# A change to a kernel

A Trainium2 kernel in raw Bass. Each change is traced through the code before it is run; then its result is given, and at the end why.

## The inputs

From the reference program:

~~~python
kernel_name = 'mk_gnn_resnorm_d4_gnn_r8_5fb842'
~~~

The reference program's inputs, by name, type and shape:

~~~text
x: float32 [12500, 64]
src: int32 [200000]
dst: int32 [200000]
edge_attr_16: float32 [200000, 16]
edge_attr_2: float32 [200000, 2]
L0_gnn_W_fc: float32 [64, 64]
L0_gnn_W_attn: float32 [1, 386]
L0_gnn_W_edge: float32 [2, 2]
L0_gnn_W_e2n: float32 [64, 2]
L0_gnn_W_m1: float32 [64, 64]
L0_gnn_W_m2: float32 [64, 64]
L2_gnn_W_att1: float32 [144, 144]
L2_gnn_b_att1: float32 [144]
L2_gnn_W_att2: float32 [1, 144]
L2_gnn_b_att2: float32 [1]
L2_gnn_W_lin: float32 [64, 64]
L2_gnn_b_lin: float32 [64]
L2_gnn_W_ih: float32 [192, 64]
L2_gnn_b_ih: float32 [192]
L2_gnn_W_hh: float32 [192, 64]
L2_gnn_b_hh: float32 [192]
L3_gnn_W: float32 [1, 128]
L3_gnn_b: float32 [1]
~~~

## The kernel

This version passes the check below. Parts that the changes do not touch are left out, as marked.

~~~python
from contextlib import ExitStack
import concourse.bass as bass
from concourse import mybir
F32 = mybir.dt.float32
BF16 = mybir.dt.bfloat16
I32 = mybir.dt.int32
ALU = mybir.AluOpType
ACT = mybir.ActivationFunctionType
AX = mybir.AxisListType.X
P = 128
NODES, D = 12500, 64
EDGES = 200000
# ... lines 13 to 18 stand in the diff
W = 1568
NQ = P * W
SPECIAL = NQ
ZROW = NQ + P
ROWS = NQ + 2 * P
SEEDS = NQ + NB * P
RING = 8
HC = 16
HSTEPS = EK // HC
CUT = 2.0 ** 120
SLOPE = 0.01
EPS = 1e-5
E2, E16 = 2, 16
RE = E16 + 2
H1 = 2 * D + E16
K3 = 3
TW = D + 2
SRC_BITS = 14
EID_BITS = 18
LOW_KEY = 512
PAD_D = (NODES + LOW_KEY) << SRC_BITS
FOLD = 8128
PAD_S = (((NODES + 96) << EID_BITS) & 0xFFFFFFFF) ^ 0x80000000
PAD_S_MINUS = (PAD_S ^ 0x80000000) - (1 << 32)
def later(s, k):
    return s >= k if isinstance(s, int) else True
class Turns:
    def __init__(self, sems, k):
        self.sems, self.k, self.n = sems, k, 0
    def numbers(self, n):
        self.n += n
        return range(self.n - n, self.n)
    def of(self, i):
        return self.sems[i % len(self.sems)]
    def done(self, i):
        return self.of(i), (i // len(self.sems) + 1) * self.k
class Stage:
    def __init__(self, sem, k, base=0):
# ... lines 57 to 64 left out
    def link(self, eng, ins):
        self.n += 1
        ins.then_inc(self.sem, 1)
        eng.wait_ge(self.sem, self.n)
# ... lines 69 to 93 left out
def build(nc, A, out):
    V, PE, AC, GP = nc.vector, nc.tensor, nc.scalar, nc.gpsimd
    with ExitStack() as top:
# ... lines 97 to 107 left out
        def dram(name, shape, dt=F32):
            return nc.dram_tensor(name, shape, dt).ap()
        sid = dram("sid", (N2,), I32)
        dsrc = dram("dsrc", (N2,), I32)
        node = {k: dram(f"node_{k}", (1 + N2,)) for k in "ds"}
# ... lines 113 to 129 left out
        node0 = {k: sbt(top, f"node0_{k}", [P, 1], I32) for k in "ds"}
        first_end = {k: sbt(top, f"first_end_{k}", [P, 1], I32) for k in "ds"}
        through = {k: sbt(top, f"through_{k}", [P, 1]) for k in "ds"}
        seed_at = {k: sbt(top, f"seed_at_{k}", [P, NB], I32) for k in "ds"}
        end_at = {k: sbt(top, f"end_at_{k}", [P, NB], I32) for k in "ds"}
# ... lines 135 to 138 left out
        e2_all = e2_raw[0:EP, :].rearrange("p (k e) -> p k e", e=E2)
# ... lines 140 to 144 left out
        loaded = sem("loaded")
# ... lines 146 to 148 left out
        late_ids = sbt(top, "late_ids", [P, 64], I32)
        alone_wide = sbt(top, "alone_wide", [P, P], I32)
        alone_slim = sbt(top, "alone_slim", [P, P], I32)
# ... lines 152 to 158 left out
        now, prior = work[:, 0:W], work[:, W:2 * W]
        powers = work[:].rearrange("p (v b t f) -> p v b t f", v=2, b=CHUNK, t=2)
        before = sbt(layer0, "before", [P, P])
# ... lines 162 to 165 left out
        spot_i = sbt(layer0, "spot_i", [P, 2, NB], I32)
# ... lines 167 to 176 left out
        keys = {k: sbt(setup, f"key_{k}", [EP, EK], I32) for k in "ds"}
        eid = sbt(setup, "eid", [EP, EK], I32)
        sign_i = sbt(setup, "sign_i", [P, 8], I32)
        sign = sbt(setup, "sign", [P, 8])
        area = sbt(setup, "area", [P, 2 * NB * D])
        part_of = lambda at, n: area[:, at:at + n]
        key = [part_of(i * TC, TC) for i in range(2)]
        load_e = [part_of((2 + E2 * i) * TC, E2 * TC).rearrange("p (e c) -> p e c", e=E2) for i in range(2)]
        swap = banks[:, 2 * 512:4 * 512].bitcast(I32)
# ... lines 186 to 219 left out
        def address_bit(j):
            if in_rows(j):
                return j - FREE + 4
            return j + ROW_TOP if j < FREE - ROW_TOP else j - (FREE - ROW_TOP)
        def way_bit(k, j):
            if in_rows(j):
                return address_bit(k) if k < LEVELS else None
            return address_bit(k) if k < FREE else None
# ... lines 228 to 231 left out
        def pairs(a, k, j):
            c, d = address_bit(j), way_bit(k, j)
# ... lines 234 to 244 left out
        def in_pairs(a, j):
            v = a.rearrange("p (x j l) -> p x j l", j=2, l=1 << address_bit(j))
            return [(v[:, :, 0, :], v[:, :, 1, :], True)]
        def swap_views(k, j):
            c, d = address_bit(j), way_bit(k, j)
# ... lines 250 to 259 left out
        def halves(a, j):
            v = a.rearrange("p e (x j l) -> p e x j l", j=2, l=1 << address_bit(j))
# ... lines 262 to 288 left out
        def sort_vector(dve, o, loads, meanwhile):
            s = sorting[o]
            n_words = 1 + E2 * bool(loads)
            for e in PLAN:
                n, k, j, side = e["n"], e["k"], e["j"], e["side"]
                if e["signs"] is not None:
                    V.tensor_scalar(key[1 - e["signs"]][:], key[e["signs"]][:], sign[:, 0:1], None,
# ... lines 296 to 301 left out
                a, b = key[side][:], key[1 - side][:]
# ... lines 303 to 321 left out
                if loads:
                    low = 1 << address_bit(j)
                    (ins_m if by_mask else ins_).then_inc(s["swap"], 1)
                    dve.wait_ge(s["swap"], n + 1)
                    if by_mask:
                        dve.wait_ge(s["copied"], copies_until(n) + 2)
                        key_was, key_to = (key[i].rearrange("p (x j l) -> p x j l", j=2, l=low) for i in (side, 1 - side))
# ... lines 329 to 348 left out
        def sort_tensor(pe, o, loads, meanwhile):
            s = sorting[o]
            n_words = 1 + E2 * bool(loads)
            used = 0
            for e in PLAN:
                if e["move"] is None:
                    for i in between(o, e["n"] - 1):
                        meanwhile(i)
                    continue
                i, want, side, ops = e["move"]
                pe.wait_ge(s["stage"], ops)
                words = [key[side]] + ([loads[e["load_from"]][:, w, :] for w in range(E2)] if loads else [])
                for w, a in enumerate(words):
                    for q in range(4):
                        bank = ps[4 + used % 4]
                        if used >= 4:
                            pe.wait_ge(s["kept"], used - 3)
                        for c in range(4):
                            f = 4 * q + c
                            from_ = a[:, f * P:(f + 1) * P] if want == "columns" else \
                                a.rearrange("p (r c) -> p c r", c=TC // P)[:, f, :]
                            mm = PE.matmul(bank[:, c * P:(c + 1) * P], from_, ident[:], start=True, stop=True,
                                           is_transpose=True, skip_group_check=True)
                        mm.then_inc(s["flipped"], 1)
                        used += 1
                    steps = between(o, e["n"] - 1)
                    for i in steps[w:] if w == n_words - 1 else steps[w:w + 1]:
                        meanwhile(i)
            pe.wait_ge(s["kept"], used)
        def sort_scalar(act, o, loads):
            s = sorting[o]
            used = 0
            for e in PLAN:
                n, k, j = e["n"], e["k"], e["j"]
                if e["move"] is not None:
                    i, want, side, ops = e["move"]
                    for w, to in enumerate([key[1 - side]] + ([loads[1 - e["load_from"]][:, w, :] for w in range(E2)]
                                                              if loads else [])):
                        for q in range(4):
                            act.wait_ge(s["flipped"], used + 1)
                            bank = ps[4 + used % 4]
                            o_ = to[:, q * 512:(q + 1) * 512]
                            if want == "columns":
                                o_ = to.rearrange("p (r c) -> p c r", c=TC // P)[:, 4 * q:4 * q + 4, :]
                                bank = bank.rearrange("p (c r) -> p c r", r=P)
                            if loads and w == 0 and want == "rows" and k < LEVELS:
                                ins = AC.activation(o_, bank, ACT.Copy, scale=sign[:, k - FREE:k - FREE + 1])
                            else:
                                ins = AC.copy(o_, bank)
                            ins.then_inc(s["kept"], 1)
                            used += 1
                if loads:
                    if e["move"] is not None:
                        act.wait_ge(s["kept"], used)
                    elif e["ops"] > 1:
                        act.wait_ge(s["stage"], e["ops"] - 1)
                    if not (in_rows(j) and j == k - 1):
                        low = 1 << address_bit(j)
                        AC.copy(swap.bitcast(F32).rearrange("p (x l) -> p x l", l=low),
                                key[e["side"]].rearrange("p (x j l) -> p x j l", j=2, l=low)[:, :, 1, :]
                                ).then_inc(s["copied"], 1)
                        AC.copy(key[1 - e["side"]][:], key[e["side"]][:]).then_inc(s["copied"], 1)
                    was, to = halves(loads[e["load_side"]], j), halves(loads[1 - e["load_side"]], j)
                    for i in range(2):
                        AC.copy(to[i], was[i]).then_inc(s["copied"], 1)
        ready = {k: sem(f"ready_{k}") for k in "ds"}
        make = Chain(sem("vector_chain"))
        def setup_gpsimd(pool):
            link = lambda ins: consts.link(pool, ins)
            link(GP.memset(zeros, 0.0))
            link(GP.iota(eid[:], [[1, EK]], base=0, channel_multiplier=EK))
            link(GP.iota(sign_i[:, 0:1], [[0, 1]], base=0, channel_multiplier=1))
            link(GP.memset(ones[:], 1.0))
            link(GP.affine_select(out=ident[:], in_=ones[:], compare_op=ALU.is_equal, fill=0.0, base=0,
                                  pattern=[[-1, P]], channel_multiplier=1))
            link(GP.affine_select(out=before[:], in_=ones[:], compare_op=ALU.is_gt, fill=0.0, base=0,
                                  pattern=[[1, P]], channel_multiplier=-1))
# ... lines 426 to 435 stand in the diff
            sp.wait_ge(padded, 1)
            sp.dma_start(X[0:LASTN, NB - 1, :], A["x"][(NB - 1) * P:, :]).then_inc(x_loaded, 16)
            sp.wait_ge(consts.sem, 1)
            z64 = seeds64[0:NQ, :].rearrange("(p c) f -> p (c f)", p=P)
            for i in range(2 * D):
                sp.dma_start(z64[:, i * (W // 2):(i + 1) * (W // 2)], zeros).then_inc(zeroed, 16)
            z1 = seeds1[0:NQ, :].rearrange("(p c) f -> p (c f)", p=P)
            for i in range(2):
                sp.dma_start(z1[:, i * (W // 2):(i + 1) * (W // 2)], zeros[:, 0:W // 2]).then_inc(zeroed, 16)
            for l in range(4):
                sp.dma_start(sums[l][NQ:, :].rearrange("(p c) f -> p (c f)", p=P),
                             zeros[:, 0:2 * RW[l]]).then_inc(zeroed, 16)
            sp.wait_ge(minus, 1)
            for k in "ds":
                sp.dma_start(node[k][None, 0:1], sign[0:1, 7:8]).then_inc(zeroed, 16)
            sp.wait_ge(zs["kept"].sem, Z_GROUPS)
            sp.dma_start(table[0].rearrange("(b p) w -> p b w", p=P), Z).then_inc(stored, 16)
            sp.wait_ge(zeroed, 16 * N_ZERO)
            sp.wait_ge(stored, 16)
        minus = sem("minus")
# ... lines 456 to 474 stand in the diff
            link(V.scalar_tensor_tensor(a, b, EID_BITS, eid[:], ALU.logical_shift_left, ALU.bitwise_or))
            link(V.tensor_scalar(b, a, 31, -1, ALU.arith_shift_right, ALU.bitwise_xor))
            link(V.scalar_tensor_tensor(ways(a, 0), ways(b, 0), -2147483648, ways(a, 0), ALU.bitwise_or, ALU.bitwise_xor))
            link(V.scalar_tensor_tensor(ways(a, 1), ways(b, 1), 1, ways(a, 1), ALU.logical_shift_right, ALU.bitwise_xor))
        def decode_s_vector(dve):
            link = lambda ins: make.link(dve, ins)
            a, b = key[SORTED][:].bitcast(I32), key[1 - SORTED][:].bitcast(I32)
            link(V.tensor_scalar(b, a, 31, -2147483648, ALU.arith_shift_right, ALU.bitwise_or))
            link(V.tensor_tensor(a, a, b, ALU.bitwise_xor))
            V.tensor_scalar(to_order(load_e[0][:, 0, :].bitcast(I32)), in_order(a), (1 << EID_BITS) - 1, None,
                            ALU.bitwise_and).then_inc(ready["s"], 1)
            link(V.tensor_scalar(b, a, EID_BITS, None, ALU.logical_shift_right))
            link(V.tensor_scalar(a, b, 8192.0, -64.0, ALU.is_ge, ALU.mult))
            V.scalar_tensor_tensor(to_order(load_e[0][:, 1, :]), in_order(b), -32.0, in_order(a), ALU.add,
                                   ALU.add).then_inc(ready["s"], 1)
        def store_s_scalar(act):
            act.wait_ge(ready["s"], 1)
# ... lines 492 to 499 stand in the diff
        seeded = {}
        def seeds_of(l):
            if l not in seeded:
                seeded[l] = again("seeded", 16, NB + 1)
            return seeded[l]
        def scatter_seeds(l, k, blocks):
            to, val = (seeds64, lambda b: X[:, b, :]) if l == 2 else (seeds1, lambda b: near_seed[:, b:b + 1])
            for b in blocks:
                GP.indirect_dma_start(to, bass.IndirectOffsetOnAxis(seed_at[k][:, b:b + 1], 0), val(b),
                                      None).then_inc(seeds_of(l).sem, 16)
        G16 = 8
        LATE_AT = ((0, 22), (22, 14), (36, 16), (52, 12))
        LATE = sum(n for _, n in LATE_AT)
        ATTRS = 32
        ATTRS_AT = W - LATE - ATTRS
        ESTEPS = ATTRS_AT // G16
        late_ids_in, late_in, late_saved = sem("late_ids_in"), sem("late_in"), sem("late_saved")
        def take_late(pool, part):
            a, n = LATE_AT[part]
            pool.wait_ge(late_ids_in, 16)
            for c in range(a, a + n):
                GP.indirect_dma_start(late_rows[:, c, :], None, A["rec16"],
                                      bass.IndirectOffsetOnAxis(late_ids[:, c:c + 1], 0)).then_inc(late_in, 16)
        def save_late(sp):
            sp.wait_ge(late_in, 16 * LATE)
            sp.dma_start(rec_s.rearrange("(p c) w -> p c w", p=P)[:, W - LATE:, :], late_rows[:]).then_inc(late_saved, 16)
            sp.wait_ge(late_saved, 32)
        taking = ExitStack()
        e_ids = base[:].bitcast(I32)
        e_rows = sbt(taking, "e_rows", [P, RING, G16, RE])
        attr_ids = sbt(taking, "attr_ids", [P, ATTRS], I32)
        attr_rows = late_rows[:, 0:ATTRS, :]
        alone_ids_in, alone_scaled = sem("alone_ids_in"), sem("alone_scaled")
        THIRD = -(-P // 3)
        attr_in = [sem(f"attr_in{i}") for i in range(3)]
        attr_begun = [0]
        def scale_attr_ids(dve):
            dve.wait_ge(alone_ids_in, 16)
            V.tensor_scalar(attr_ids[:], attr_ids[:], 4.0 * RE, None, ALU.mult).then_inc(alone_scaled, 1)
        def take_attrs(sp, n):
            records = A["rec16"].rearrange("n w -> (n w)").bitcast(mybir.dt.uint8)
            for p in range(attr_begun[0], min(attr_begun[0] + n, P)):
                if p == 0:
                    sp.wait_ge(alone_scaled, 1)
                _, at = nc.values_load_multi_w_load_instructions(
                    attr_ids[p:p + 1, :], [mybir.EngineType.SP], min_val=0, max_val=(EDGES - 1) * 4 * RE,
                    skip_runtime_bounds_check_because="the sorted edge numbers of real and padded places are under EDGES")
                for c in range(ATTRS):
                    sp.dma_start(attr_rows[p:p + 1, c, :].bitcast(mybir.dt.uint8),
                                 records[bass.ds(at[c], 4 * RE)].rearrange("(o w) -> o w", o=1)
                                 ).then_inc(attr_in[p // THIRD], 16)
                attr_begun[0] = p + 1
        def save_attrs(sp):
            for i in range(3):
                sp.wait_ge(attr_in[i], 16 * ATTRS * (min((i + 1) * THIRD, P) - i * THIRD))
            sp.dma_start(rec_s.rearrange("(p c) w -> p c w", p=P)[:, ATTRS_AT:ATTRS_AT + ATTRS, :],
                         attr_rows).then_inc(late_saved, 16)
        E_SAVE = 4
        ESAVES = ESTEPS // E_SAVE
        per_half = lambda name, k: [again(f"{name}{h}", k, (ESAVES + 1 - h) // 2) for h in range(2)]
        e_ids_in = sem("e_ids_in")
        e_rows_in, e_saved = per_half("rows_in", 16 * G16 * E_SAVE), per_half("saved", 16)
        SEEDS_AT = 3 * ESTEPS // 4
        seated = sem("seated")
        def take_gpsimd(pool):
            pool.wait_ge(e_ids_in, 16)
            def one(s, r, u):
                if u % E_SAVE == 0 and later(s, RING):
                    pool.wait_ge(*e_saved[u // E_SAVE].done(r - 1))
                if s == SEEDS_AT:
                    pool.wait_ge(seated, 1)
                    scatter_seeds(0, "d", range(NB))
                for g in range(G16):
                    GP.indirect_dma_start(e_rows[:, u, g, :], None, A["rec16"],
                                          bass.IndirectOffsetOnAxis(e_ids[:, s * G16 + g:s * G16 + g + 1], 0)
                                          ).then_inc(e_rows_in[u // E_SAVE].sem, 16)
# ... lines 576 to 581 stand in the diff
            take_attrs(sp, 3)
            to = rec_s.rearrange("(p c) w -> p c w", p=P)
            def save(i, r, h):
                sp.wait_ge(*e_rows_in[h].done(r))
                n = E_SAVE * G16
                sp.dma_start(to[:, i * n:(i + 1) * n, :], e_rows[:, E_SAVE * h:E_SAVE * (h + 1), :, :]
                             ).then_inc(e_saved[h].sem, 16)
                take_attrs(sp, 3)
                if i == ESAVES - 2:
                    save_attrs(sp)
            in_turn(ESAVES, 2, [(0, save)])
            sp.wait_ge(late_saved, 16)
            for h in range(2):
                sp.wait_ge(*e_saved[h].done((ESAVES + 1 - h) // 2 - 1))
        nodes0 = ExitStack()
        digit = {k: work[0:EP, i * EK:(i + 1) * EK].bitcast(BF16).rearrange("p (j c) -> p j c", j=2)
                 for i, k in enumerate("ds")}
        digit_i = eid
        count_j = sbt(nodes0, "count_j", [P, P, HC], BF16)
        chain = make
        link0 = lambda dve, ins: chain.link(dve, ins)
        iotas = sem("iotas")
        def iotas_gpsimd(pool):
            GP.iota(count_j[:], [[1, P], [0, HC]], base=0, channel_multiplier=0,
                    allow_small_or_imprecise_dtypes=True).then_inc(iotas, 1)
            GP.iota(node_no[:], [[P, NB]], base=0, channel_multiplier=1,
                    allow_small_or_imprecise_dtypes=True).then_inc(iotas, 1)
            GP.iota(p_no[:], [[0, 1]], base=0, channel_multiplier=W,
                    allow_small_or_imprecise_dtypes=True).then_inc(iotas, 1)
        def flags_sync(sp, k):
            if k == "s":
                sp.wait_ge(flags_free, 1)
            sp.dma_start(now, node[k][1:1 + NQ].rearrange("(p c) -> p c", p=P)).then_inc(flags_in[k], 16)
            sp.dma_start(prior, node[k][0:NQ].rearrange("(p c) -> p c", p=P)).then_inc(flags_in[k], 16)
        flags_free = sem("flags_free")
        def flags_vector(dve, k):
            link = lambda ins: link0(dve, ins)
            dve.wait_ge(flags_in[k], 32)
            link(V.tensor_tensor(same[k][:], now[:], prior[:], ALU.is_equal))
            link(V.tensor_copy(node0[k][:], now[:, 0:1]))
            link(V.tensor_scalar(carry[k][:], same[k][:], -1.0, CUT, ALU.add, ALU.mult))
            link(V.tensor_tensor_scan(now[:], same[k][:], ones[:, 0:1].to_broadcast([P, W]), 1.0, ALU.mult, ALU.mult))
            link(V.tensor_reduce(stat[:, 0:1], now[:], AX, ALU.add))
            link(V.tensor_scalar(through[k][:], stat[:, 0:1], float(W), None, ALU.is_equal))
            link(V.tensor_scalar(stat[:, 1:2], stat[:, 0:1], -1.0, 0.0, ALU.add, ALU.max))
            link(V.tensor_tensor(stat[:, 1:2], stat[:, 1:2], p_no[:], ALU.add))
            ins = V.tensor_copy(first_end[k][:], stat[:, 1:2])
            link(ins)
# ... lines 630 to 639 stand in the diff
            V.memset(stat[:, 6:7], 0).then_inc(paired, 1)
            dve.wait_ge(paired, 1)
        e2_in, paired = sem("e2_in"), sem("paired")
        def decode_d_vector(dve):
            link = lambda ins: make.link(dve, ins)
            a, b = key[SORTED][:].bitcast(I32), key[1 - SORTED][:].bitcast(I32)
            V.tensor_scalar(to_order(b), in_order(a), (1 << SRC_BITS) - 1, None, ALU.bitwise_and).then_inc(ready["d"], 1)
            dve.wait_ge(ready["d"], 1)
            link(V.tensor_scalar(a, a, SRC_BITS, None, ALU.logical_shift_right))
            V.tensor_scalar(to_order(work[:, 0:TC]), in_order(a), -float(LOW_KEY), None,
                            ALU.add).then_inc(ready["d"], 1)
        tidied = sem("tidied")
        def store_d_scalar(act):
            act.wait_ge(ready["d"], 1)
            act.dma_start(dsrc.rearrange("(p c) -> p c", p=P),
                          key[1 - SORTED][:].bitcast(I32)).then_inc(sorted_out["d"], 16)
            act.wait_ge(sorting["d"]["stage"], N_STAGES)
            AC.copy(load_e[1 - LOAD_SORTED].rearrange("p e (h c) -> p e h c", h=1 << ROW_TOP),
                    load_e[LOAD_SORTED].rearrange("p e (c h) -> p e h c", h=1 << ROW_TOP)).then_inc(tidied, 1)
            act.wait_ge(ready["d"], 2)
            act.dma_start(node["d"][1:].rearrange("(p c) -> p c", p=P), work[:, 0:TC]).then_inc(sorted_out["d"], 16)
            act.wait_ge(tidied, 1)
# ... lines 662 to 668 stand in the diff
        e2_back = sem("e2_back")
        hist = {k: dict(hot=again("hist_hot", 2, HSTEPS), summed=again("hist_sum", 1, HSTEPS)) for k in "ds"}
        def digits_vector(dve, k):
            link = lambda ins: link0(dve, ins)
            link(V.tensor_scalar(digit_i[:], keys[k][:], P - 1, None, ALU.bitwise_and))
            link(V.tensor_copy(digit[k][:, 0, :], digit_i[:]))
            link(V.tensor_scalar(digit_i[:], keys[k][:], 7, None, ALU.logical_shift_right))
            link(V.tensor_copy(digit[k][:, 1, :], digit_i[:]))
        def hist_vector(dve):
            def one(i):
                k, s = "ds"[i // HSTEPS], i % HSTEPS
                h, summed = hist[k]["hot"], hist[k]["summed"]
                if i >= HOTS:
                    dve.wait_ge(*(summed.done(s - HOTS) if s >= HOTS else hist["d"]["summed"].done(i - HOTS)))
                for j, n in ((0, P), (1, NB)):
                    V.tensor_tensor(hot[j][0:EP, i % HOTS, 0:n, :], count_j[0:EP, 0:n, :],
                                    digit[k][:, j, None, s * HC:(s + 1) * HC].to_broadcast([EP, n, HC]),
                                    ALU.is_equal).then_inc(h.sem, 1)
            return one
        def degree_vector(dve, k):
            i = "ds".index(k)
            dve.wait_ge(*hist[k]["summed"].done(HSTEPS - 1))
            V.tensor_copy(degree[k], ps[i][:, 0:NB]).then_inc(degree_in, 1)
        def hist_tensor(pe):
            def one(i):
                k, s = "ds"[i // HSTEPS], i % HSTEPS
                pe.wait_ge(*hist[k]["hot"].done(s))
                for c in range(HC):
                    mm = PE.matmul(ps["ds".index(k)][:, 0:NB], hot[0][0:EP, i % HOTS, :, c], hot[1][0:EP, i % HOTS, 0:NB, c],
                                   start=s == 0 and c == 0, stop=True, skip_group_check=True)
                mm.then_inc(hist[k]["summed"].sem, 1)
            return one
        placed = {k: sem(f"placed_{k}") for k in "ds"}
        degree_in = sem("degree_in")
        def place_bank(k):
            return ps[0][:, P:3 * P] if k == "d" else ps[6][:, 0:2 * P]
        def places_tensor(pe, k):
            counts = place_bank(k)
# ... lines 707 to 768 left out
        def weights_sync(sp):
            for to, a in ((w_fc[:, 0, :], "w_fc"), (w_fc[:, 1, :], "w_fc"), (w_z[0:D, 0:D], "w_fc_t"),
# ... lines 771 to 773 left out
                sp.dma_start(to, A[a]).then_inc(w_loaded, 16)
# ... lines 775 to 819 left out
        def means_tensor(pe):
            pe.wait_ge(degree_in, 2)
            for b in range(NB):
                mm = PE.matmul(ps[0][0:D, 3 * P:3 * P + 2], Z[:, b, 0:D], degrees[:, :, b], start=b == 0,
                               stop=b == NB - 1, skip_group_check=True)
            mm.then_inc(mean_summed, 1)
# ... lines 826 to 856 left out
            dve.wait_ge(moment_spread, 1)
            link(V.tensor_copy(moment[:].rearrange("p (t i) f -> p i t f", t=2),
                               ps[4][:, 0:4 * D].rearrange("p (i t f) -> p i t f", i=2, t=2)))
            link(V.tensor_scalar(sgn[:], moment[:, 2:4, :], 0.0, None, ALU.is_ge))
            link(V.tensor_scalar(sgn[:], sgn[:], 2.0, -1.0, ALU.mult, ALU.add))
            link(V.tensor_tensor(moment[:, 2:4, :], moment[:, 2:4, :], sgn[:], ALU.mult))
            V.tensor_scalar(moment[:], moment[:], 1e-37, None, ALU.max).then_inc(moments_in, 1)
            dve.wait_ge(roots_out, 3)
            link(V.tensor_tensor(root[:, 2:4, :], root[:, 2:4, :], sgn[:], ALU.mult))
            link(V.tensor_tensor(root[:], root[:], moment_w[:], ALU.mult))
            link(V.tensor_reduce(shift[:], root[:].rearrange("p m f -> p (m f)"), AX, ALU.add))
        def moments_tensor(pe):
            pe.wait_ge(mean_cut, 2)
            PE.matmul(ps[4][:, 0:2 * D], ones[0:D, :], spread_out[0:D, :, 0:D], start=True,
                      stop=True).then_inc(mean_spread, 1)
            for c, (i, g) in enumerate(PARTS):
                pe.wait_ge(*powers_of["cube"].done(c))
                for b in range(CHUNK):
                    mm = PE.matmul(ps[5][:, 2 * i:2 * i + 2], powers[:, c % 2, b, :, :].rearrange("p t f -> p (t f)"),
                                   degrees[:, :, g * CHUNK + b], start=g == 0 and b == 0,
                                   stop=g == NB // CHUNK - 1 and b == CHUNK - 1, skip_group_check=True)
                mm.then_inc(powers_of["summed"].sem, 1)
            pe.wait_ge(moment_cut, 2)
            PE.matmul(ps[4][:, 0:4 * D], ones[:], spread_out[:].rearrange("p i m -> p (i m)"), start=True,
                      stop=True).then_inc(moment_spread, 1)
        def moments_scalar(act):
            for c in range(len(PARTS)):
                act.wait_ge(*powers_of["dev"].done(c))
                AC.activation(powers[:, c % 2, :, 0, :], powers[:, c % 2, :, 1, :],
                              ACT.Square).then_inc(powers_of["square"].sem, 1)
            act.wait_ge(moments_in, 1)
            AC.sqrt(root[:, 0:2, :], moment[:, 0:2, :]).then_inc(roots_out, 1)
            AC.activation(root[:, 2:4, :], moment[:, 2:4, :], ACT.Ln).then_inc(roots_out, 1)
            act.wait_ge(roots_out, 2)
            AC.activation(root[:, 2:4, :], root[:, 2:4, :], ACT.Exp, scale=1.0 / 3.0).then_inc(roots_out, 1)
        DEGREE_AT, PLACE_AT, SEAT_AT = HSTEPS + 6, HSTEPS + 8, HSTEPS + 14
        def first_hist_vector(dve):
# ... lines 894 to 899 stand in the diff
                        dve.wait_ge(iotas, 3)
                    one(i)
            return after
        def last_hist_vector(dve):
            one = hist_vector(dve)
            def after(n):
                for i in between("d", n):
                    one(i)
                    if i == DEGREE_AT:
                        degree_vector(dve, "d")
                    if i == SEAT_AT:
                        places_vector(dve, "d")
                        V.memset(stat[:, 7:8], 0.0).then_inc(seated, 1)
                if n == LAST_MOVE:
                    degree_vector(dve, "s")
            return after
        def last_hist_tensor(pe):
            one = hist_tensor(pe)
            def count(i):
                one(i)
                if i == PLACE_AT:
                    places_tensor(pe, "d")
            return count
        with nc.Block() as block:
            @block.gpsimd
# ... lines 925 to 974 stand in the diff
        setup.close()
        SEVENTHS = [(14 * g, 14) for g in range(7)]
        FIRST_AT = 2
        node0_made = sem("node0_made")
        near_in = sem("near_in")
        near_count = [0]
        tail = dict(turned=sem("tail_turned"), gaps=sem("tail_gaps"), factors=sem("tail_factors"),
                    first=sem("tail_first"), mixed=sem("tail_mixed"), back=sem("tail_back"), kept=sem("tail_kept"),
                    stored=sem("tail_stored"), free=sem("tail_free"))
        tail_chain = make
        node_chain = make
        LAYERS = [0]
        SCANNED = [0, 1, 3]
        FH = 34
        sources_in = sem("sources_in")
        SP_STRIDE, SP_FIRST = {0: 46, 1: 46, 2: 64, 3: 46}, {0: 2, 1: 0, 2: 1, 3: 0}
        ASIDE, ASIDE_LEAD, EIGHTH = 3, 11, P // 8
        ACT_STRIDE, ACT_EVERY, ACT_FIRST, ACT_LEAD = 56, {0: 1, 1: 2, 3: 1}, {0: 2, 1: 1, 3: 1}, {0: 6, 1: 7, 3: 6}
        QUARTERS = [(0, 32), (32, 32), (64, 32), (96, 32)]
        ACT_PARTS = {0: QUARTERS, 1: [(0, 24), (24, 24), (48, 24), (72, 24), (96, 16), (112, 16)], 3: QUARTERS}
        ACT_AT = P // 2
        alone_at_byte = [alone_wide, alone_slim, alone_slim, alone_wide]
        byte_view = lambda a: a.bitcast(mybir.dt.uint8)
        sp_rows_in = Turns([sem(f"sp_rows_in{i}") for i in range(8)], 16 * P)
        act_rows_in = Turns([sem(f"act_rows_in{i}") for i in range(5)], 16 * P)
        def fetch_row(eng, l, to, at, landed):
            flat = byte_view(table[l].rearrange("n w -> (n w)"))
            eng.dma_start(byte_view(to), flat[bass.ds(at, 4 * TWL[l])].rearrange("(o w) -> o w", o=1)).then_inc(landed, 16)
        def row_places(l, engine, q, a, n):
            _, at = nc.values_load_multi_w_load_instructions(
                alone_at_byte[l][q:q + 1, a:a + n], [engine], min_val=0,
                max_val=(NODES - 1) * 4 * TWL[l],
                skip_runtime_bounds_check_because="source nodes of real and padded places are under NODES")
            return at
        def load_places(sp, q, n, words):
            with nc.allow_non_contiguous_dma(reason="single words of a few columns, once"):
                sp.dma_start(alone_slim[q:q + n, :], words).then_inc(alone_ids_in, 16)
        def edge_layer(l, k, kind, got, extra=None, first_do={}, node_stage=None):
# ... lines 1013 to 1021 left out
            with ExitStack() as ctx:
# ... lines 1023 to 1034 left out
                else:
                    sources = buf("sources", [P, W], I32)
# ... lines 1037 to 1106 left out
                def edge_gpsimd(pool):
                    def one(s, r, u):
# ... lines 1109 to 1120 left out
                        for g in range(G):
                            if s * G + g in alone:
                                continue
                            at = slab[:, u, g * RE + E16 + 1:g * RE + RE].bitcast(I32) if gated else \
# ... lines 1125 to 1144 left out
                def edge_sync(sp):
# ... lines 1146 to 1158 left out
                    if gated:
                        flat = rec_s[0:NQ, RE - 1:RE].bitcast(I32).rearrange("(i c) w -> c (i w)", c=W)
# ... lines 1161 to 1211 left out
                def edge_vector(dve):
# ... lines 1213 to 1261 left out
                    def fill(g):
                        def one(s, r, u):
# ... lines 1264 to 1269 left out
                            go_on = runs_on[:, u, g:g + 1].bitcast(I32).to_broadcast([P, D])
# ... lines 1271 to 1559 left out
                with nc.Block() as block:
                    @block.gpsimd
                    def _(pool):
                        edge_gpsimd(pool)
                    @block.sync
                    def _(sp):
                        if gated:
                            sp.wait_ge(slab_free, 1)
                        edge_sync(sp)
                    @block.vector
                    def _(dve):
                        edge_vector(dve)
                    @block.tensor
                    def _(pe):
                        edge_tensor(pe)
                    @block.scalar
                    def _(act):
                        edge_scalar(act)
# ... lines 1578 to 1701 left out
        def gated_weights_sync(sp):
            for to, a in ((w_in[0:D, :], A["w_att1_t"][D + E16:, :]), (w_in[D:, :], A["w_att1_t"][0:D, :]),
                          (w_out[:], A["w_att2"].to_broadcast([P, H1])),
                          (b_out[:], A["b_att2"][None, :].to_broadcast([P, 1])),
                          (w_hh_t[:], A["w_hh_t"]), (b_col[:], A["b_lin"][:, None]),
                          (b_row[:, 0:3 * D], A["b_ih"][None, :]), (b_row[:, 3 * D:6 * D], A["b_hh"][None, :]),
                          (b_row[:, 6 * D:], A["b_lin"][None, :]),
                          (w3[:].rearrange("p e f -> p (e f)"), A["w3"].to_broadcast([P, 2 * D])),
                          (b3[:], A["b3"][None, :].to_broadcast([P, 1]))):
                sp.dma_start(to, a).then_inc(w2_loaded, 16)
            sp.wait_ge(w2_clear, 1)
            for to, a in ((w_all[0:D, 0:2 * D], A["w_ih_t"][:, 0:2 * D]), (w_all[0:D, 3 * D:4 * D], A["w_ih_t"][:, 2 * D:]),
                          (w_all[D:, 4 * D:], A["w_lin_t"]), (w_lin[:, D:], A["w_lin"])):
                sp.dma_start(to, a).then_inc(w2_loaded, 16)
            for g in range(7):
                sp.dma_start(w_each[g * RE:g * RE + E16, g, :], A["w_att1_t"][D:D + E16, :]).then_inc(w2_loaded, 16)
                sp.dma_start(w_each[g * RE + E16:g * RE + E16 + 1, g, :],
                             A["b_att1"][None, :]).then_inc(w2_loaded, 16)
# ... lines 1720 to 1749 left out
        def gated_nodes(groups):
# ... lines 1751 to 1754 left out
            def stage(buf, idle):
# ... lines 1756 to 1775 left out
                ways = lambda bank, w: [ps[bank + v][:, 0:J * w].rearrange("p (j f) -> p j f", f=w) for v in range(2)]
                both, hidden_in, message_in = ways(0, 2 * D), ways(2, 2 * D), ways(4, D)
# ... lines 1778 to 1785 left out
                def vector(dve, got, ended):
# ... lines 1787 to 1817 left out
                    def center(b, *_):
# ... lines 1819 to 1823 left out
                        link(V.copy_predicated(y, each(none[:, v, 0:n].bitcast(I32), n), x))
# ... lines 1825 to 1949 left out
_SHAPES = dict(x="x", src="src", dst="dst", edge_attr_16="e16", edge_attr_2="e2", L0_gnn_W_fc="w_fc",
# ... lines 1951 to 1955 left out
def kernel(**inputs):
# ... lines 1957 to 1960 left out
    arrays, A = {}, {}
    def give(name, a):
        a = np.ascontiguousarray(a)
        arrays["in_" + name] = a
        A[name] = nc.dram_tensor("in_" + name, a.shape, mybir.dt.from_np(a.dtype), kind="ExternalInput").ap()
# ... lines 1966 to 1970 left out
    e16, dst = np.asarray(inputs["edge_attr_16"]), np.asarray(inputs["dst"])
    give("rec16", np.concatenate([e16, np.ones((EDGES, 1), np.float32), dst[:, None].view(np.float32)], axis=1))
# ... lines 1973 to 1979 left out
    build(nc, A, out)
    r = run_bass_kernel_spmd(nc, [arrays], core_ids=[0])
    return r.results[0]["out"]
~~~

## The check

Each version is built for the chip and then run in the instruction-level simulator with its race detector on. The run must end, and the outputs must be finite and agree with the reference within bounds. A version can fail by a data race, a semaphore race, a deadlock, NaN or inf, wrong values, a read of memory that it has not written, or a refusal by the build. The simulator fills memory that was never written with NaN and refuses most reads of bytes that still belong to an earlier tile.

## Change 1, to the kernel above

~~~diff
--- before.py
+++ after.py
@@ -13,6 +13,7 @@
 NB = -(-NODES // P)
 LASTN = NODES - (NB - 1) * P
 EP, EK = 125, 1600
+WIDE = 112
 LEVELS, FREE = 18, 11
 TC = 1 << FREE
 N2 = P * TC
@@ -426,10 +427,12 @@
         N_CONSTS = 6
         N_ZERO = 2 * D + 2 + 4 + 2
         def setup_sync(sp):
-            for k, a in (("s", "src"), ("d", "dst")):
-                sp.dma_start(keys[k][:], A[a].rearrange("(p k) -> p k", p=EP)).then_inc(loaded, 16)
+            places = {k: A[a].rearrange("(p k) -> p k", p=EP) for k, a in (("s", "src"), ("d", "dst"))}
+            for a, b in ((0, WIDE), (WIDE, EP)):
+                sp.dma_start(keys["s"][a:b, :], places["s"][a:b, :]).then_inc(loaded, 16)
             weights_sync(sp)
             sp.dma_start(x_t, A["x_t"]).then_inc(w_loaded, 16)
+            sp.dma_start(keys["d"][:], places["d"]).then_inc(e2_in, 16)
             sp.dma_start(e2_all, A["e2"].rearrange("(p k) e -> p k e", p=EP)).then_inc(e2_in, 16)
             sp.dma_start(X[:, 0:NB - 1, :],
                          A["x"][0:(NB - 1) * P, :].rearrange("(b p) f -> p b f", p=P)).then_inc(x_loaded, 16)
@@ -456,19 +459,20 @@
         def signs_vector(dve):
             link = lambda ins: make.link(dve, ins)
             V.memset(X[:, NB - 1, :], 0.0).then_inc(padded, 1)
+            V.memset(sign[:, 7:8], -1.0).then_inc(minus, 1)
+            for w in range(2):
+                halved = key[0][:].bitcast(I32).rearrange("p (x d l) -> p x d l", d=2, l=1 << address_bit(1))
+                link(V.memset(halved[:, :, w, :], (PAD_S, PAD_S_MINUS)[w]))
             dve.wait_ge(consts.sem, 3)
             for m in range(1, 7):
                 link(V.tensor_scalar(sign_i[:, m:m + 1], sign_i[:, 0:1], m, 1, ALU.logical_shift_right,
                                      ALU.bitwise_and))
             link(V.tensor_scalar(sign_i[:, 0:1], sign_i[:, 0:1], 1, None, ALU.bitwise_and))
             link(V.tensor_scalar(sign[:, 0:7], sign_i[:, 0:7], -2.0, 1.0, ALU.mult, ALU.add))
-            V.memset(sign[:, 7:8], -1.0).then_inc(minus, 1)
         def keys_s_vector(dve):
             link = lambda ins: make.link(dve, ins)
             a, b = key[0][0:EP, 0:EK].bitcast(I32), key[1][0:EP, 0:EK].bitcast(I32)
             ways = lambda v, w: v.rearrange("p (x d l) -> p x d l", d=2, l=1 << address_bit(1))[:, :, w, :]
-            for w in range(2):
-                link(V.memset(ways(key[0][:].bitcast(I32), w), (PAD_S, PAD_S_MINUS)[w]))
             dve.wait_ge(loaded, 32)
             link(V.tensor_scalar(a, keys["s"][:], float(FOLD), 64.0, ALU.is_ge, ALU.mult))
             link(V.scalar_tensor_tensor(b, keys["s"][:], 32.0, a, ALU.add, ALU.add))
@@ -492,8 +496,7 @@
             act.dma_start(sid.rearrange("(p c) -> p c", p=P),
                           load_e[0][:, 0, :].bitcast(I32)).then_inc(sorted_out["s"], 16)
             act.wait_ge(ready["s"], 2)
-            act.dma_start(node["s"][1:].rearrange("(p c) -> p c", p=P), load_e[0][:, 1, :]).then_inc(sorted_out["s"], 16)
-            act.wait_ge(sorted_out["s"], 32)
+            act.dma_start(node["s"][1:].rearrange("(p c) -> p c", p=P), load_e[0][:, 1, :]).then_inc(sorted_out["d"], 16)
         sorted_out = {k: sem(f"sorted_out_{k}") for k in "ds"}
         flags_in = {k: sem(f"flags_in_{k}") for k in "ds"}
         cleared = make
@@ -576,6 +579,7 @@
             in_turn(ESTEPS, RING, [(0, one)])
         def take_sync(sp):
             ids = sid[0:NQ].rearrange("(p c) -> p c", p=P)
+            sp.wait_ge(sorted_out["s"], 16)
             sp.dma_start(e_ids, ids).then_inc(e_ids_in, 16)
             sp.dma_start(attr_ids[:], ids[:, ATTRS_AT:ATTRS_AT + ATTRS]).then_inc(alone_ids_in, 16)
             sp.dma_start(late_ids[:], ids[:, W - LATE:]).then_inc(late_ids_in, 16)
@@ -630,10 +634,12 @@
         def keys_d_vector(dve):
             link = lambda ins: make.link(dve, ins)
             a, b = key[0][0:EP, 0:EK].bitcast(I32), key[1][0:EP, 0:EK].bitcast(I32)
+            dve.wait_ge(ready["s"], 2)
             link(V.memset(key[0][:].bitcast(I32), PAD_D))
             link(V.tensor_scalar(b, keys["d"][:], float(LOW_KEY), None, ALU.add))
             link(V.scalar_tensor_tensor(a, b, SRC_BITS, keys["s"][:], ALU.logical_shift_left, ALU.bitwise_or))
-            dve.wait_ge(e2_in, 16)
+            dve.wait_ge(sorted_out["s"], 16)
+            dve.wait_ge(sorted_out["d"], 16)
             for w in range(E2):
                 link(V.memset(load_e[0][:, w, :], 0.0))
                 link(V.tensor_copy(load_e[0][0:EP, w, 0:EK], e2_all[:, :, w]))
@@ -662,7 +668,7 @@
             for w in range(E2):
                 act.dma_start(e_sorted[w].rearrange("(p c) -> p c", p=P),
                               load_e[1 - LOAD_SORTED][:, w, :]).then_inc(sorted_out["d"], 16)
-            act.wait_ge(sorted_out["d"], 64)
+            act.wait_ge(sorted_out["d"], 80)
         def e2_sync(sp):
             for w in range(E2):
                 sp.dma_start(e2_d[:, w, :], e_sorted[w][0:NQ].rearrange("(p c) -> p c", p=P)).then_inc(e2_back, 16)
@@ -894,6 +900,7 @@
             one = hist_vector(dve)
             def after(n):
                 if n + 1 in MOVES and MOVES[n + 1][0] < BARE_MOVES:
+                    dve.wait_ge(e2_in, 32)
                     digits_vector(dve, "ds"[MOVES[n + 1][0]])
                 for i in between("s", n):
                     if i == 0:
@@ -925,50 +932,39 @@
             def _(pool):
                 setup_gpsimd(pool)
                 iotas_gpsimd(pool)
+                take_gpsimd(pool)
             @block.sync
             def _(sp):
                 setup_sync(sp)
+                take_sync(sp)
             @block.vector
             def _(dve):
                 signs_vector(dve)
+                keys_s_vector(dve)
                 dve.wait_ge(consts.sem, N_CONSTS)
-                keys_s_vector(dve)
                 sort_vector(dve, "s", [], first_hist_vector(dve))
                 decode_s_vector(dve)
+                keys_d_vector(dve)
+                scale_attr_ids(dve)
+                sort_vector(dve, "d", load_e, last_hist_vector(dve))
+                decode_d_vector(dve)
             @block.tensor
             def _(pe):
                 pe.wait_ge(consts.sem, N_CONSTS)
                 weights_tensor(pe)
                 z_tensor(pe)
                 sort_tensor(pe, "s", [], hist_tensor(pe))
+                sort_tensor(pe, "d", load_e, last_hist_tensor(pe))
+                means_tensor(pe)
             @block.scalar
             def _(act):
                 weights_scalar(act)
                 z_scalar(act)
                 sort_scalar(act, "s", [])
                 store_s_scalar(act)
-        with nc.Block() as block:
-            @block.gpsimd
-            def _(pool):
-                take_gpsimd(pool)
-            @block.sync
-            def _(sp):
-                take_sync(sp)
-            @block.scalar
-            def _(act):
                 act.wait_ge(paired, 1)
                 sort_scalar(act, "d", load_e)
                 store_d_scalar(act)
-            @block.vector
-            def _(dve):
-                keys_d_vector(dve)
-                scale_attr_ids(dve)
-                sort_vector(dve, "d", load_e, last_hist_vector(dve))
-                decode_d_vector(dve)
-            @block.tensor
-            def _(pe):
-                sort_tensor(pe, "d", load_e, last_hist_tensor(pe))
-                means_tensor(pe)
         z0.close()
         nodes0.close()
         taking.close()
~~~

### Trace

1. Hunks in order:
- `WIDE = 112` is a new constant.
- `setup_sync`: the src load becomes two row pieces on `loaded`. The dst load moves after `x_t` and counts on `e2_in`.
- `signs_vector`: the `minus` memset and the pad memset of `key[0]` come before the `consts` wait.
- `store_s_scalar`: the node store counts on `sorted_out["d"]`, and the final wait of 32 goes.
- `take_sync`: gains a wait for `sorted_out["s"]` 16.
- `keys_d_vector`: waits for `ready["s"]` 2, then `sorted_out["s"]` 16 and `["d"]` 16. The `e2_in` wait goes.
- `store_d_scalar`: 64 becomes 80.
- `first_hist_vector`: `e2_in` 32 before the digits.
- The two blocks become one, so the barrier between them goes. `keys_s_vector` runs before the `N_CONSTS` wait.

2. Source load. Rows 0:112 and 112:125 cover all 125 rows, and each piece adds 16. `dve.wait_ge(loaded, 32)` therefore needs both pieces in full. The Trainium skill says two DMAs sharing a semaphore can meet a partial count early; here the wait is for the full total of everything ever added, so no partial mix meets it.

3. dst load. `e2_in` receives 16 from `keys["d"]` and 16 from `e2_all`. Who reads `keys["d"]` first? `digits_vector(dve, "d")` does, behind `dve.wait_ge(e2_in, 32)`, again the full total. `keys_d_vector` reads `keys["d"]` and `e2_all` later on the same queue, after `sort_vector(dve, "s", ...)`, whose callbacks held that wait. The move lines that place the callback are left out, but digits of "d" must be made for the histogram to run, and the new line precedes them. SP issues these loads before its first wait in the printed lines.

4. Early memsets. `V.memset(sign[:, 7:8], -1.0)` touches column 7; the later `sign[:, 0:7]` write is disjoint from the DMA reading `sign[0:1, 7:8]`. The pad memset goes through `halved`, the same view as the old `ways(key[0]..., w)`, with both calls under `link`. So it is complete before `keys_s_vector` writes `a` over rows 0:125. Its order changes against the GPSIMD constants and against VectorE's own `sign_i` and `sign` operations, which write other names. `ident`, `ones` and `before` have their own names; where `zeros` lives is left out.

5. `keys_s_vector` before `N_CONSTS`. It needs `eid`. The links on GPSIMD are `zeros` 1, `eid` 2, `sign_i` 3, each waited for before the next. `dve.wait_ge(consts.sem, 3)` in `signs_vector` stands ahead of it. The printed part uses no later constant, and `sort_vector` still follows the wait for 6.

6. End of the s sort into `keys_d_vector`. Could the memset of `key[0]` overtake the last `scalar_tensor_tensor` of `decode_s_vector`, which is not linked? That operation makes `ready["s"]` 2, and the new wait asks for 2, so both unlinked readers of the key halves are done. PE's last reads of the s keys and ScalarE's last copies back belong to the sort's final moves, which the vector sort consumed.

7. `load_e[0]`. Word 0 is read by the `sid` store, word 1 by the node store, both issued from ScalarE. Is either still in flight when `V.memset(load_e[0][:, w, :], 0.0)` runs? `sorted_out["s"]` 16 covers the first and `sorted_out["d"]` 16 the second. Could another increment fill the latter 16? The other four on that semaphore are in `store_d_scalar`, behind `ready["d"]` or the d sort, which come after this vector wait. Only the node store can meet it. At the end 16 + 16 + 16 + 32 = 80, matching the new constant, so `node["s"]` is complete at block end too.

8. SP and GPSIMD. `setup_sync` ends by waiting for `zeroed` in full and `stored`; then `take_sync` waits for `sorted_out["s"]` 16 and reads `sid`. That semaphore has one contributor. Could GPSIMD scatter into `seeds1` while SP is still zeroing it? `take_gpsimd` begins with `pool.wait_ge(e_ids_in, 16)`, and that load is issued only after the `zeroed` wait. The same chain orders the write of `base` through `e_ids`. Scatter operands remain behind `seated`.

9. Removed barrier on PE. Does `means_tensor` read `Z` without ScalarE's copies being ordered? Its own wait is `degree_in` 2. But ScalarE runs `z_scalar` before `sort_scalar`, its queue is strict FIFO according to the Trainium skill, and PE waits `s["kept"]` to the full count on ScalarE copies issued later. The `Z` copies precede those copies. The body of `z_scalar` is left out, yet nothing printed puts them elsewhere.

10. PSUM. The sort uses `ps[4 + used % 4]`. `used` restarts at 0 for d, and `pe.wait_ge(s["kept"], used)` ends the s sort with all four banks evacuated. The swap banks 2 and 3 are written by ScalarE only after `paired`, hence after the vector's s sort. `hist_tensor` accumulates in banks 0 and 1; `degree_vector` waits for `summed` before reading. `sorting[o]` is separate per order, so restarted counts do not mix.

11. Deadlock. Vector waits on `sorted_out`, and ScalarE issues those stores after `ready["s"]` without waiting on vector again until `paired`. `scale_attr_ids` waits on `alone_ids_in`, which SP issues before its `alone_scaled` wait. SP's earlier waits on `padded`, `minus` and `zs["kept"]` come from early instructions. PE's s histogram steps are fed by vector steps of the same sort. GPSIMD waits for `seated` late, and nothing in the vector's path to it needs GPSIMD rows. No cycle closes.

12. Vector in the d phase beside SP's setup. Would a hidden alias of `zeros` or `Z` be overwritten early? `scale_attr_ids` waits for a load that SP issues after `zeroed` and `stored`, ahead of the d sort's vector writes. ScalarE may start its first d copies after `paired` alone; its targets are `load_e[1]`, `key[1]` and the swap banks. Aliases of those with `zeros` are left out and stay undecided.

13. Weighing. Each hazard of the lost barrier has a replacement wait in the diff or an older chain. The riskiest new access is the zeroing of `load_e[0]` word 1 while the node store may still read it, closed by `dve.wait_ge(sorted_out["d"], 16)`. The forecast is a pass, with the remaining doubt on aliases in omitted lines.

Verdict before the run: it passes the check (chance of passing: 80 in 100).

### Result

The version passed the check. It also gave the right result on a Trainium2 chip.

## Why change 1 passed

A near version failed with a data race:

~~~text
RaceCondition: Single-core race (core 0)
WRITE(area) without proper synchronization with prior op READ(area) which is DVE instruction #453, but this WRITE is only synchronized with DVE instructions through #452.
Prior Instruction I-18200 : DVE TensorScalarPtr wait:S[vector_chain]>=28 out=[dt.float32@area_set+6144:[[12544, 128], [1, 2048]]] in=[dt.int32@area_set+2048:[[12544, 128], [1, 4], [4, 512]], -32, dt.int32@area_set:[[12544, 128], [1, 4], [4, 512]]] op0=AluOpType.add reverse0=False op1=AluOpType.add reverse1=False apply_transpose=False is_tensor_scalar_addr=False is_scalar_tensor_tensor=True is_tensor_tensor_scan=False negate_second_output=False  update:S[ready_s]++1
[cut]
~~~

From that version to this one:

~~~diff
--- before.py
+++ after.py
@@ -635,4 +635,5 @@
             link = lambda ins: make.link(dve, ins)
             a, b = key[0][0:EP, 0:EK].bitcast(I32), key[1][0:EP, 0:EK].bitcast(I32)
+            dve.wait_ge(ready["s"], 2)
             link(V.memset(key[0][:].bitcast(I32), PAD_D))
             link(V.tensor_scalar(b, keys["d"][:], float(LOW_KEY), None, ALU.add))
~~~

The most fragile place is the seam between `decode_s_vector` and `keys_d_vector`, which the change puts back to back on VectorE. The last operation of the decode is a `V.scalar_tensor_tensor` that is not under `link`. It only adds to `ready["s"]`, while `keys_d_vector` opens with `V.memset(key[0][:].bitcast(I32), PAD_D)`.

The message names that operation as DVE #453: its output is at `area_set+6144`, word 1 of `load_e[0]`, and it reads at offsets 2048 and 0, which are `key[1]` and `key[0]`. It updates `S[ready_s]`. The unsynchronised write is ordered only through #452. The message as cut does not print the writer, but the two versions differ only in `dve.wait_ge(ready["s"], 2)` just before the memset, so the memset is the likely writer.

With the line, both unlinked operations have completed, since each adds 1 and the wait asks for 2. The rule comes from the message and the code: to the race detector, sharing the VectorE queue does not order a write after an earlier read; a wait that covers the read's completion, an explicit drain or a barrier such as a Block's end has to stand between. In the kernel before the change the end of the first `nc.Block()` stood between the two functions.

The Trainium skill measures stale same-engine read-after-write; for this write-after-read it states no hazard. The near version on the chip: not run.

The trace in hindsight. The forecast was right. Step 6 decided it: it asked whether the `key[0]` memset could overtake the unlinked last operation and closed that with the new wait for 2, the pair that the near version's message, which names the read, and its one-line diff point to. Step 13 named another access, `load_e[0]` word 1, as the riskiest; its closing line also stands.

Recounted: 16 + 16 + 16 + 32 is 80, and three links precede the wait for 3. 

Steps 9 and 12 rested on left-out bodies and aliases, as did part of step 3 on the callback's place and step 6 on the sort's final moves. The pass shows that no such alias raced in the simulated run.

To carry over: when two blocks are merged, check whether the last operations before the removed boundary were waited for by anyone on their own engine; an unlinked reader needs a wait that covers its completion, or an explicit drain, before the next function overwrites its input.
